# Redistribution of the low-half weight splits between the Pool and Vector engines

A Trainium2 kernel in raw Bass, reviewed for correctness before it was run.

## The reference

~~~python
import numpy as np
import jax
import jax.numpy as jnp
def _softmax(x, axis=-1):
    return jax.nn.softmax(x, axis=axis)
def _gelu(x):
    return jax.nn.gelu(x, approximate=True)
def _silu(x):
    return jax.nn.silu(x)
def _sigmoid(x):
    return jax.nn.sigmoid(x)
def _layernorm(x, axis=-1, eps=1e-05):
    m = jnp.mean(x, axis=axis, keepdims=True)
    v = jnp.var(x, axis=axis, keepdims=True)
    return (x - m) / jnp.sqrt(v + eps)
def _scatter_add(tgt, idx, src, axis=0):
    return tgt.at[idx].add(src)
def _segment_sum(src, seg, n):
    return jax.ops.segment_sum(src, seg, n)
kernel_name = 'mk_rec_standalone_d1_rec_r8_314484'
def setup_inputs(seed: int=0):
    np.random.seed(seed)
    _w = jnp.asarray
    def _rec_inputs():
        import jax
        import jax.numpy as jnp
        _rk = jax.random.key(seed)
        r_white_indices = jnp.stack([jax.random.randint(jax.random.fold_in(jax.random.fold_in(_rk, 1), 0), (2048,), 0, 4476, jnp.int32), jax.random.randint(jax.random.fold_in(jax.random.fold_in(_rk, 1), 1), (2048,), 0, 4476, jnp.int32), jax.random.randint(jax.random.fold_in(jax.random.fold_in(_rk, 1), 2), (2048,), 0, 4476, jnp.int32), jax.random.randint(jax.random.fold_in(jax.random.fold_in(_rk, 1), 3), (2048,), 0, 4476, jnp.int32), jax.random.randint(jax.random.fold_in(jax.random.fold_in(_rk, 1), 4), (2048,), 0, 4476, jnp.int32), jax.random.randint(jax.random.fold_in(jax.random.fold_in(_rk, 1), 5), (2048,), 0, 4476, jnp.int32), jax.random.randint(jax.random.fold_in(jax.random.fold_in(_rk, 1), 6), (2048,), 0, 4476, jnp.int32), jax.random.randint(jax.random.fold_in(jax.random.fold_in(_rk, 1), 7), (2048,), 0, 4476, jnp.int32), jax.random.randint(jax.random.fold_in(jax.random.fold_in(_rk, 1), 8), (2048,), 0, 4476, jnp.int32), jax.random.randint(jax.random.fold_in(jax.random.fold_in(_rk, 1), 9), (2048,), 0, 4476, jnp.int32), jax.random.randint(jax.random.fold_in(jax.random.fold_in(_rk, 1), 10), (2048,), 0, 4476, jnp.int32), jax.random.randint(jax.random.fold_in(jax.random.fold_in(_rk, 1), 11), (2048,), 0, 4476, jnp.int32), jax.random.randint(jax.random.fold_in(jax.random.fold_in(_rk, 1), 12), (2048,), 0, 4476, jnp.int32), jax.random.randint(jax.random.fold_in(jax.random.fold_in(_rk, 1), 13), (2048,), 0, 4476, jnp.int32), jax.random.randint(jax.random.fold_in(jax.random.fold_in(_rk, 1), 14), (2048,), 0, 4476, jnp.int32), jax.random.randint(jax.random.fold_in(jax.random.fold_in(_rk, 1), 15), (2048,), 0, 4476, jnp.int32), jax.random.randint(jax.random.fold_in(jax.random.fold_in(_rk, 1), 16), (2048,), 0, 4476, jnp.int32), jax.random.randint(jax.random.fold_in(jax.random.fold_in(_rk, 1), 17), (2048,), 0, 4476, jnp.int32), jax.random.randint(jax.random.fold_in(jax.random.fold_in(_rk, 1), 18), (2048,), 0, 4476, jnp.int32), jax.random.randint(jax.random.fold_in(jax.random.fold_in(_rk, 1), 19), (2048,), 1, 4476, jnp.int32), jax.random.randint(jax.random.fold_in(jax.random.fold_in(_rk, 1), 20), (2048,), 0, 4476, jnp.int32), jax.random.randint(jax.random.fold_in(jax.random.fold_in(_rk, 1), 21), (2048,), 0, 4476, jnp.int32), jax.random.randint(jax.random.fold_in(jax.random.fold_in(_rk, 1), 22), (2048,), 0, 4476, jnp.int32), jax.random.randint(jax.random.fold_in(jax.random.fold_in(_rk, 1), 23), (2048,), 0, 4476, jnp.int32), jax.random.randint(jax.random.fold_in(jax.random.fold_in(_rk, 1), 24), (2048,), 0, 4476, jnp.int32), jax.random.randint(jax.random.fold_in(jax.random.fold_in(_rk, 1), 25), (2048,), 0, 4476, jnp.int32), jax.random.randint(jax.random.fold_in(jax.random.fold_in(_rk, 1), 26), (2048,), 0, 4476, jnp.int32), jax.random.randint(jax.random.fold_in(jax.random.fold_in(_rk, 1), 27), (2048,), 0, 4476, jnp.int32), jax.random.randint(jax.random.fold_in(jax.random.fold_in(_rk, 1), 28), (2048,), 0, 4476, jnp.int32), jax.random.randint(jax.random.fold_in(jax.random.fold_in(_rk, 1), 29), (2048,), 0, 4476, jnp.int32)], axis=1)
        r_black_indices = jnp.stack([jax.random.randint(jax.random.fold_in(jax.random.fold_in(_rk, 2), 0), (2048,), 0, 4476, jnp.int32), jax.random.randint(jax.random.fold_in(jax.random.fold_in(_rk, 2), 1), (2048,), 0, 4476, jnp.int32), jax.random.randint(jax.random.fold_in(jax.random.fold_in(_rk, 2), 2), (2048,), 0, 4476, jnp.int32), jax.random.randint(jax.random.fold_in(jax.random.fold_in(_rk, 2), 3), (2048,), 0, 4476, jnp.int32), jax.random.randint(jax.random.fold_in(jax.random.fold_in(_rk, 2), 4), (2048,), 0, 4476, jnp.int32), jax.random.randint(jax.random.fold_in(jax.random.fold_in(_rk, 2), 5), (2048,), 0, 4476, jnp.int32), jax.random.randint(jax.random.fold_in(jax.random.fold_in(_rk, 2), 6), (2048,), 0, 4475, jnp.int32), jax.random.randint(jax.random.fold_in(jax.random.fold_in(_rk, 2), 7), (2048,), 0, 4476, jnp.int32), jax.random.randint(jax.random.fold_in(jax.random.fold_in(_rk, 2), 8), (2048,), 0, 4476, jnp.int32), jax.random.randint(jax.random.fold_in(jax.random.fold_in(_rk, 2), 9), (2048,), 0, 4476, jnp.int32), jax.random.randint(jax.random.fold_in(jax.random.fold_in(_rk, 2), 10), (2048,), 0, 4476, jnp.int32), jax.random.randint(jax.random.fold_in(jax.random.fold_in(_rk, 2), 11), (2048,), 0, 4476, jnp.int32), jax.random.randint(jax.random.fold_in(jax.random.fold_in(_rk, 2), 12), (2048,), 0, 4476, jnp.int32), jax.random.randint(jax.random.fold_in(jax.random.fold_in(_rk, 2), 13), (2048,), 0, 4476, jnp.int32), jax.random.randint(jax.random.fold_in(jax.random.fold_in(_rk, 2), 14), (2048,), 0, 4476, jnp.int32), jax.random.randint(jax.random.fold_in(jax.random.fold_in(_rk, 2), 15), (2048,), 0, 4476, jnp.int32), jax.random.randint(jax.random.fold_in(jax.random.fold_in(_rk, 2), 16), (2048,), 0, 4476, jnp.int32), jax.random.randint(jax.random.fold_in(jax.random.fold_in(_rk, 2), 17), (2048,), 0, 4476, jnp.int32), jax.random.randint(jax.random.fold_in(jax.random.fold_in(_rk, 2), 18), (2048,), 0, 4476, jnp.int32), jax.random.randint(jax.random.fold_in(jax.random.fold_in(_rk, 2), 19), (2048,), 0, 4476, jnp.int32), jax.random.randint(jax.random.fold_in(jax.random.fold_in(_rk, 2), 20), (2048,), 0, 4476, jnp.int32), jax.random.randint(jax.random.fold_in(jax.random.fold_in(_rk, 2), 21), (2048,), 0, 4476, jnp.int32), jax.random.randint(jax.random.fold_in(jax.random.fold_in(_rk, 2), 22), (2048,), 0, 4476, jnp.int32), jax.random.randint(jax.random.fold_in(jax.random.fold_in(_rk, 2), 23), (2048,), 0, 4476, jnp.int32), jax.random.randint(jax.random.fold_in(jax.random.fold_in(_rk, 2), 24), (2048,), 0, 4476, jnp.int32), jax.random.randint(jax.random.fold_in(jax.random.fold_in(_rk, 2), 25), (2048,), 0, 4476, jnp.int32), jax.random.randint(jax.random.fold_in(jax.random.fold_in(_rk, 2), 26), (2048,), 0, 4476, jnp.int32), jax.random.randint(jax.random.fold_in(jax.random.fold_in(_rk, 2), 27), (2048,), 0, 4476, jnp.int32), jax.random.randint(jax.random.fold_in(jax.random.fold_in(_rk, 2), 28), (2048,), 0, 4476, jnp.int32), jax.random.randint(jax.random.fold_in(jax.random.fold_in(_rk, 2), 29), (2048,), 0, 4476, jnp.int32)], axis=1)
        return (r_white_indices, r_black_indices)
    r_white_indices, r_black_indices = _rec_inputs()
    def _L0_rec_setup():
        import jax, jax.numpy as jnp
        import numpy as np
        FEATURE_COUNT = 4476
        NUM_ACTIVE = 30
        BATCH = 2048
        HIDDEN = 512
        def _one_hot_features(indices):
            B = indices.shape[0]
            feats = jnp.zeros((B, FEATURE_COUNT), jnp.float32)
            batch_idx = jnp.broadcast_to(jnp.arange(B)[:, None], indices.shape)
            return feats.at[batch_idx, indices].set(1.0)
        key = jax.random.key(seed)
        ks = jax.random.split(key, 8)
        return {'white_indices': jax.random.randint(ks[0], (BATCH, NUM_ACTIVE), 0, FEATURE_COUNT), 'black_indices': jax.random.randint(ks[1], (BATCH, NUM_ACTIVE), 0, FEATURE_COUNT), 'ft_w': jax.random.normal(ks[2], (HIDDEN, FEATURE_COUNT), jnp.float32) * 0.1, 'w1': jax.random.normal(ks[3], (HIDDEN, 2 * HIDDEN), jnp.float32) * 0.1, 'b1': jnp.zeros((HIDDEN,), jnp.float32), 'w2': jax.random.normal(ks[4], (HIDDEN // 2, HIDDEN), jnp.float32) * 0.1, 'b2': jnp.zeros((HIDDEN // 2,), jnp.float32), 'w3': jax.random.normal(ks[5], (HIDDEN // 4, HIDDEN // 2), jnp.float32) * 0.1, 'b3': jnp.zeros((HIDDEN // 4,), jnp.float32), 'wo': jax.random.normal(ks[6], (1, HIDDEN // 4), jnp.float32) * 0.1, 'bo': jnp.zeros((1,), jnp.float32)}
    _L0_rec_all = _L0_rec_setup()
    _L0_rec_in = {k: v for k, v in _L0_rec_all.items() if k in ('ft_w', 'w1', 'b1', 'w2', 'b2', 'w3', 'b3', 'wo', 'bo')}
    del _L0_rec_all
    return {'r_white_indices': r_white_indices, 'r_black_indices': r_black_indices, 'L0_rec_ft_w': _L0_rec_in['ft_w'], 'L0_rec_w1': _L0_rec_in['w1'], 'L0_rec_b1': _L0_rec_in['b1'], 'L0_rec_w2': _L0_rec_in['w2'], 'L0_rec_b2': _L0_rec_in['b2'], 'L0_rec_w3': _L0_rec_in['w3'], 'L0_rec_b3': _L0_rec_in['b3'], 'L0_rec_wo': _L0_rec_in['wo'], 'L0_rec_bo': _L0_rec_in['bo']}
def reference(r_white_indices, r_black_indices, L0_rec_ft_w, L0_rec_w1, L0_rec_b1, L0_rec_w2, L0_rec_b2, L0_rec_w3, L0_rec_b3, L0_rec_wo, L0_rec_bo):
    import jax
    import jax.numpy as jnp
    def _L0_rec_ref(white_indices, black_indices, ft_w, w1, b1, w2, b2, w3, b3, wo, bo):
        import jax, jax.numpy as jnp
        import numpy as np
        FEATURE_COUNT = 4476
        NUM_ACTIVE = 30
        BATCH = 2048
        HIDDEN = 512
        def _one_hot_features(indices):
            B = indices.shape[0]
            feats = jnp.zeros((B, FEATURE_COUNT), jnp.float32)
            batch_idx = jnp.broadcast_to(jnp.arange(B)[:, None], indices.shape)
            return feats.at[batch_idx, indices].set(1.0)
        def transform(idx):
            feats = _one_hot_features(idx)
            return jnp.clip(feats @ ft_w.T, -1.0, 1.0)
        w = transform(white_indices)
        b = transform(black_indices)
        h = jnp.concatenate([w, b], axis=1)
        h = jax.nn.relu(h @ w1.T + b1)
        h = jax.nn.relu(h @ w2.T + b2)
        h = jax.nn.relu(h @ w3.T + b3)
        out = h @ wo.T + bo
        return out.squeeze(-1)
    y = _L0_rec_ref(r_white_indices, r_black_indices, L0_rec_ft_w, L0_rec_w1, L0_rec_b1, L0_rec_w2, L0_rec_b2, L0_rec_w3, L0_rec_b3, L0_rec_wo, L0_rec_bo)
    return y
_drawn_inputs = setup_inputs
def setup_inputs(seed=0):
    import zlib
    import numpy as np
    out = dict(_drawn_inputs(seed))
    spreads = {'L0_rec_b1': (0.0, 0.1), 'L0_rec_b2': (0.0, 0.1), 'L0_rec_b3': (0.0, 0.1)}
    factors = {}
    for name, (base, spread) in spreads.items():
        noise = np.random.default_rng([zlib.crc32(name.encode()), seed]).standard_normal(out[name].shape)
        drawn = base * np.exp(spread * noise) if base else spread * noise
        out[name] = jnp.asarray(drawn.astype(out[name].dtype))
    for name, factor in factors.items():
        out[name] = (out[name] * factor).astype(out[name].dtype)
    return out
~~~

## The kernel before

This version passed the check below.

~~~python
import concourse.bass as bass
from concourse import mybir
from contextlib import ExitStack
SIDES = 2
ACTIVE = 30
FEATURES = 4476
HIDDEN = 512
BATCH = 2048
TILE = 128
HIGHS = -(-FEATURES // TILE)
PADDED = HIGHS * TILE
CHUNK = 512
PAIRS = BATCH // CHUNK
ROWS = 4
CHAINS = 3
GATHERED = CHAINS * TILE // SIDES
COUNTED = CHUNK - GATHERED
QUADS = COUNTED // ROWS
ALL_QUADS = SIDES * PAIRS * QUADS
INDEX_PART = (ALL_QUADS - QUADS) // 2
PAIRS_OF_INDICES = ROWS * ACTIVE
GROUP = 4
GROUPS = QUADS // GROUP
COUNTS = HIGHS * ROWS
COUNT_STRIDE = 256
UNIT_TILES = HIDDEN // TILE
SECTIONS = 5
SECTION = HIGHS // SECTIONS
SECTION_COLUMNS = SECTION * TILE
RING = 5
H1 = 512
H2 = 256
H3 = 128
MAX_FLOAT_EXPONENT_PAIR = 254
SCALED_EXPONENT = 14
def nnue_kernel(nc, indices, gather_indices, code_table, unit_matrix, ft_w, feature_rows, w1, w2, w3, biases, bo, out):
    F32, F16, I32 = mybir.dt.float32, mybir.dt.float16, mybir.dt.int32
    ALU, ACT, AX = mybir.AluOpType, mybir.ActivationFunctionType, mybir.AxisListType
    ctx = ExitStack()
    with ctx:
        def sb(name, shape, dt):
            return ctx.enter_context(nc.sbuf_tensor(name, shape, dt))
        def pb(name, shape, dt):
            return ctx.enter_context(nc.psum_tensor(name, shape, dt))
        def sem(name):
            return ctx.enter_context(nc.semaphore(name))
        weights = sb("weights", [TILE, 2, HIGHS, HIDDEN], F16)
        multihot_region = sb("multihot_region", [TILE, (HIGHS * COUNTED * (SIDES - 1) + 2 * 2 * PADDED)], F16)
        multihot = [multihot_region[:, HIGHS * COUNTED * i:HIGHS * COUNTED * (i + 1)]
                    .rearrange("p (k n) -> p k n", n=COUNTED) for i in range(SIDES)]
        mlp_region = sb("mlp_region", [TILE, 8 * H1 + 4 * H2 + 2 * H3], F32)
        hidden_region = sb("hidden_region", [TILE, H1 // TILE + SIDES * UNIT_TILES, CHUNK], F32)
        hidden1 = hidden_region[:, 0:H1 // TILE, :]
        hidden0 = hidden_region[:, H1 // TILE:, :]
        small_region = sb("small_region", [TILE, 2 * 2 * SECTION_COLUMNS], F16)
        high_hot = sb("high_hot", [PAIRS_OF_INDICES, RING, COUNTS, GROUP], F16)
        low_hot = sb("low_hot", [PAIRS_OF_INDICES, RING, TILE, GROUP], F16)
        high = sb("high", [PAIRS_OF_INDICES, ALL_QUADS], F16)
        low = sb("low", [PAIRS_OF_INDICES, ALL_QUADS], F16)
        codes = sb("codes", [PAIRS_OF_INDICES, COUNTS + TILE, GROUP], F16)
        high_codes = codes[:, 0:COUNTS, :]
        low_codes = codes[:, COUNTS:COUNTS + TILE, :]
        section_largest = sb("section_largest", [TILE, UNIT_TILES, SECTIONS], F32)
        largest = sb("largest", [TILE, UNIT_TILES], F32)
        power = sb("power", [TILE, UNIT_TILES], I32)
        unscale = sb("unscale", [TILE, UNIT_TILES], F32)
        scale = sb("scale", [TILE, UNIT_TILES], F32)
        bias = sb("bias", [TILE, 8], F32)
        bias_out = sb("bias_out", [1, 1], F32)
        listed = sb("listed", [TILE, PAIRS, CHAINS, ACTIVE], I32)
        equal = sb("equal", [TILE, CHAINS, ACTIVE, ACTIVE - 1], F16)
        repeated = sb("repeated", [TILE, CHAINS, ACTIVE], F16)
        rows_wanted = sb("rows_wanted", [TILE, CHAINS, ACTIVE], I32)
        sums = [sb(f"sums{chain}", [TILE, HIDDEN], F32) for chain in range(CHAINS)]
        unit_matrix32 = sb("unit_matrix32", [TILE, TILE], F32)
        hidden_words = hidden_region[:, :, :].rearrange("p k n -> p (k n)")
        stages = [hidden_words[:, hidden_words.shape[1] - PADDED:]]
        stages += [multihot_region[:, HIGHS * COUNTED + 2 * PADDED * i:HIGHS * COUNTED + 2 * PADDED * (i + 1)]
                   .bitcast(F32) for i in range(2)]
        stages += [mlp_region[:, 0:PADDED]]
        w1_sb = mlp_region[:, 0:8 * H1].rearrange("p (k n) -> p k n", n=H1)
        w2_sb = mlp_region[:, 8 * H1:8 * H1 + 4 * H2].rearrange("p (k n) -> p k n", n=H2)
        w3_sb = mlp_region[:, 8 * H1 + 4 * H2:].rearrange("p (k n) -> p k n", n=H3)
        index = hidden_words[0:PAIRS_OF_INDICES, 0:ALL_QUADS].bitcast(I32)
        high_int = hidden_words[0:PAIRS_OF_INDICES, ALL_QUADS:ALL_QUADS + INDEX_PART].bitcast(I32)
        identity_at = hidden_words.shape[1] - PADDED - TILE // 2
        identity = hidden_words[:, identity_at:identity_at + TILE // 2].bitcast(F16)
        assert ALL_QUADS + INDEX_PART <= identity_at and identity_at + TILE // 2 <= H1 // TILE * CHUNK
        split = small_region[:, :].rearrange("p (s h n) -> p s h n", s=2, h=2)
        hidden2 = small_region[:, 0:2 * 2 * CHUNK].bitcast(F32).rearrange("p (k n) -> p k n", n=CHUNK)
        hidden3 = small_region[:, 4 * CHUNK:6 * CHUNK].bitcast(F32)
        scores = hidden2[0:1, 0, :]
        transform_banks = pb("transform", [TILE, 2, CHUNK], F32)
        transform = transform_banks[:, :, 0:COUNTED]
        counts = pb("counts", [TILE, 2, GROUP, COUNT_STRIDE], F32)
        layer = pb("layer", [TILE, 2, CHUNK], F32)
        turned = [layer[:, i, :].bitcast(F16)[:, 0:SECTION_COLUMNS] for i in range(2)]
        index_loaded = sem("index_loaded")
        codes_loaded = sem("codes_loaded")
        identity_loaded = sem("identity_loaded")
        first_stage_loaded = [sem(f"first_stage{s}_loaded") for s in range(SECTIONS)]
        stage_loaded = [None] + [sem(f"stage{m}_loaded") for m in range(1, UNIT_TILES)]
        mlp_loaded = sem("mlp_loaded")
        bias_loaded = sem("bias_loaded")
        pad_cleared = sem("pad_cleared")
        index_steps = sem("index_steps")
        onehots_ready = sem("onehots_ready")
        counted = sem("counted")
        multihot_ready = sem("multihot_ready")
        maxima_found = sem("maxima_found")
        scale_steps = sem("scale_steps")
        listed_loaded = sem("listed_loaded")
        equal_cleared = sem("equal_cleared")
        repeat_steps = sem("repeat_steps")
        rows_ready = sem("rows_ready")
        gathered = [sem(f"gathered{chain}") for chain in range(CHAINS)]
        sums_turned = sem("sums_turned")
        sums_clipped = sem("sums_clipped")
        high_split = sem("high_split")
        low_split = sem("low_split")
        pool_split = sem("pool_split")
        section_scaled = sem("section_scaled")
        high_turned = sem("high_turned")
        low_turned = sem("low_turned")
        high_placed = sem("high_placed")
        low_placed = sem("low_placed")
        transform_done = sem("transform_done")
        transform_read = sem("transform_read")
        hidden0_ready = sem("hidden0_ready")
        layer_done = sem("layer_done")
        layer_read = sem("layer_read")
        stored = sem("stored")
        LAYER_BANKS = H1 // TILE + H2 // TILE + H3 // TILE + 1
        def wait_low_split(engine, n):
            if n > 0:
                engine.wait_ge(low_split, vector_splits(n))
            if n in POOL_SECTIONS:
                engine.wait_ge(pool_split, POOL_SECTIONS.index(n) + 1)
        block = ctx.enter_context(nc.Block())
        @block.sync
        def _(sp):
            sp.dma_start(index, indices).then_inc(index_loaded, 16)
            for s in range(SECTIONS):
                columns = slice(s * SECTION_COLUMNS, min((s + 1) * SECTION_COLUMNS, FEATURES))
                sp.dma_start(stages[0][:, columns], ft_w[0:TILE, columns]).then_inc(first_stage_loaded[s], 16)
            for m in range(1, UNIT_TILES):
                sp.dma_start(stages[m][:, 0:FEATURES], ft_w[m * TILE:(m + 1) * TILE, :])\
                    .then_inc(stage_loaded[m], 16)
            sp.dma_start(listed[:, :, :, :], gather_indices).then_inc(listed_loaded, 16)
            sp.wait_ge(high_split, UNIT_TILES * SECTIONS)
            wait_low_split(sp, UNIT_TILES * SECTIONS - 1)
            sp.dma_start(w1_sb, w1).then_inc(mlp_loaded, 16)
            sp.dma_start(w2_sb, w2).then_inc(mlp_loaded, 16)
            sp.dma_start(w3_sb, w3).then_inc(mlp_loaded, 16)
            with sp.Fori(0, PAIRS) as pair:
                sp.wait_ge(layer_read, LAYER_BANKS * pair + LAYER_BANKS)
                sp.dma_start(out[0:1, bass.ds(pair * CHUNK, CHUNK)], scores).then_inc(stored, 16)
            sp.wait_ge(stored, 16 * PAIRS)
        @block.gpsimd
        def _(pool):
            for stage in stages:
                nc.gpsimd.memset(stage[:, FEATURES:PADDED], 0.0).then_inc(pad_cleared, 1)
            nc.gpsimd.memset(equal[:, :, :, :], 0.0).then_inc(equal_cleared, 1)
            nc.gpsimd.memset(unit_matrix32[:, :], 0.0).then_inc(equal_cleared, 1)
            pool.wait_ge(equal_cleared, 2)
            nc.gpsimd.affine_select(out=unit_matrix32[:, :], in_=unit_matrix32[:, :], compare_op=ALU.not_equal,
                                    fill=1.0, base=0, pattern=[[-1, TILE]], channel_multiplier=1)\
                .then_inc(equal_cleared, 1)
            for i, n in enumerate(POOL_SECTIONS):
                m, s = divmod(n, SECTIONS)
                section = stages[m][:, s * SECTION_COLUMNS:(s + 1) * SECTION_COLUMNS]
                pool.wait_ge(high_split, n + 1)
                nc.gpsimd.tensor_scalar(section, section, scale[:, m:m + 1], 1.0, ALU.mult, ALU.mult)\
                    .then_inc(section_scaled, 1)
                pool.wait_ge(section_scaled, i + 1)
                if n >= 2:
                    pool.wait_ge(low_turned, n - 1)
                nc.gpsimd.tensor_tensor(split[:, n % 2, 1, :], section, split[:, n % 2, 0, :],
                                        ALU.subtract).then_inc(pool_split, 1)
            with pool.Fori(0, PAIRS) as pair:
                pool.wait_ge(rows_ready, pair + 1)
                for j in range(ACTIVE):
                    for chain in range(CHAINS):
                        if j:
                            pool.wait_ge(gathered[chain], 16 * ACTIVE * pair + 16 * j)
                        pool.nop(nofuse=True)
                        nc.gpsimd.indirect_dma_start(
                            out=sums[chain][:, :], out_offset=None, in_=feature_rows,
                            in_offset=bass.IndirectOffsetOnAxis(ap=rows_wanted[:, chain, j:j + 1], axis=0),
                            compute_op=ALU.add if j else ALU.bypass).then_inc(gathered[chain], 16)
        @block.vector
        def _(dve):
            def split_indices(part, first, size):
                quads = slice(first, first + size)
                to = slice(0, size)
                nc.vector.tensor_scalar(high_int[:, to], index[:, quads], 7, None,
                                        ALU.arith_shift_right).then_inc(index_steps, 1)
                dve.wait_ge(index_steps, 3 * part + 1)
                nc.vector.tensor_copy(high[:, quads], high_int[:, to]).then_inc(index_steps, 1)
                dve.wait_ge(index_steps, 3 * part + 2)
                nc.vector.scalar_tensor_tensor(out=low[:, quads], in0=high[:, quads], scalar=-float(TILE),
                                               in1=index[:, quads], op0=ALU.mult, op1=ALU.add)\
                    .then_inc(index_steps, 1)
                dve.wait_ge(index_steps, 3 * part + 3)
            def compare(group, slot, ring_full=True):
                if ring_full:
                    dve.wait_ge(counted, group - (RING - 1))
                quads = bass.ds(group * GROUP, GROUP)
                nc.vector.tensor_tensor(
                    high_hot[:, slot, :, :], high_codes,
                    high[:, quads].unsqueeze(1).to_broadcast([PAIRS_OF_INDICES, COUNTS, GROUP]), ALU.is_equal)
                nc.vector.tensor_tensor(
                    low_hot[:, slot, :, :], low_codes,
                    low[:, quads].unsqueeze(1).to_broadcast([PAIRS_OF_INDICES, TILE, GROUP]), ALU.is_equal)\
                    .then_inc(onehots_ready, 1)
            def section_maximum(m, s):
                if m == 0:
                    dve.wait_ge(first_stage_loaded[s], 16)
                else:
                    dve.wait_ge(stage_loaded[m], 16)
                dve.wait_ge(pad_cleared, m + 1)
                nc.vector.tensor_reduce(section_largest[:, m, s:s + 1],
                                        stages[m][:, s * SECTION_COLUMNS:(s + 1) * SECTION_COLUMNS], AX.X,
                                        ALU.max, apply_absolute_value=True).then_inc(maxima_found, 1)
            def weight_scale(m):
                dve.wait_ge(maxima_found, SECTIONS * (m + 1))
                column = slice(m, m + 1)
                nc.vector.tensor_reduce(largest[:, column], section_largest[:, m, :], AX.X, ALU.max)\
                    .then_inc(scale_steps, 1)
                dve.wait_ge(scale_steps, 4 * m + 1)
                nc.vector.tensor_scalar(power[:, column], largest[:, column].bitcast(I32), 0xFF << 23, None,
                                        ALU.bitwise_and).then_inc(scale_steps, 1)
                dve.wait_ge(scale_steps, 4 * m + 2)
                nc.vector.tensor_scalar(unscale[:, column].bitcast(I32), power[:, column],
                                        float((SCALED_EXPONENT + 1) << 23), float(SCALED_EXPONENT << 23),
                                        ALU.max, ALU.subtract).then_inc(scale_steps, 1)
                dve.wait_ge(scale_steps, 4 * m + 3)
                nc.vector.tensor_scalar(scale[:, column].bitcast(I32), unscale[:, column].bitcast(I32),
                                        -1.0, float(MAX_FLOAT_EXPONENT_PAIR << 23),
                                        ALU.mult, ALU.add).then_inc(scale_steps, 1)
                dve.wait_ge(scale_steps, 4 * m + 4)
            def split_low(n):
                m, s = divmod(n, SECTIONS)
                if n in POOL_SECTIONS:
                    return
                dve.wait_ge(high_split, n + 1)
                if n >= 2:
                    dve.wait_ge(low_turned, n - 1)
                nc.vector.scalar_tensor_tensor(
                    out=split[:, n % 2, 1, :], in0=stages[m][:, s * SECTION_COLUMNS:(s + 1) * SECTION_COLUMNS],
                    scalar=scale[:, m:m + 1], in1=split[:, n % 2, 0, :],
                    op0=ALU.mult, op1=ALU.subtract).then_inc(low_split, 1)
            def place_low(n):
                m, s = divmod(n, SECTIONS)
                dve.wait_ge(low_turned, n + 1)
                nc.vector.tensor_copy(weights[:, 1, s * SECTION:(s + 1) * SECTION, m * TILE:(m + 1) * TILE],
                                      turned[1].rearrange("p (k n) -> p k n", n=TILE))\
                    .then_inc(low_placed, 1)
            def find_rows(pair):
                for d in range(1, ACTIVE):
                    last = nc.vector.tensor_tensor(
                        equal[:, :, d:ACTIVE, d - 1], listed[:, bass.ds(pair, 1), :, d:ACTIVE].squeeze(1),
                        listed[:, bass.ds(pair, 1), :, 0:ACTIVE - d].squeeze(1), ALU.is_equal)
                last.then_inc(repeat_steps, 1)
                dve.wait_ge(repeat_steps, 2 * pair + 1)
                nc.vector.tensor_reduce(repeated[:, :, :], equal[:, :, :, :], AX.X, ALU.max)\
                    .then_inc(repeat_steps, 1)
                dve.wait_ge(repeat_steps, 2 * pair + 2)
                nc.vector.scalar_tensor_tensor(
                    out=rows_wanted[:, :, :], in0=repeated[:, :, :], scalar=float(FEATURES),
                    in1=listed[:, bass.ds(pair, 1), :, :].squeeze(1), op0=ALU.mult, op1=ALU.max)\
                    .then_inc(rows_ready, 1)
            def clip_sums(pair):
                for chain in range(CHAINS):
                    dve.wait_ge(sums_turned, CHAINS * pair + chain + 1)
                    if chain < SIDES:
                        to = hidden0[:, UNIT_TILES * chain:UNIT_TILES * (chain + 1), COUNTED:COUNTED + TILE]
                        units = layer[:, chain, :].rearrange("p (m n) -> p m n", n=TILE)
                    else:
                        to = hidden0[:, :, COUNTED + TILE:CHUNK].rearrange("p (s m) n -> p s m n", s=SIDES)
                        units = transform_banks[:, 0, :].rearrange("p (m s n) -> p s m n", s=SIDES, m=UNIT_TILES)
                    nc.vector.tensor_scalar(to, units, 1.0, -1.0, ALU.min, ALU.max).then_inc(sums_clipped, 1)
            def clip(unit_tile, bank, row, m):
                dve.wait_ge(transform_done, unit_tile + 1)
                nc.vector.tensor_scalar(hidden0[:, row, 0:COUNTED], transform[:, bank, :],
                                        unscale[:, bass.ds(m, 1)], 1.0, ALU.mult, ALU.min)\
                    .then_inc(transform_read, 1)
                dve.wait_ge(transform_read, unit_tile + 1)
                nc.vector.tensor_scalar(hidden0[:, row, 0:COUNTED], hidden0[:, row, 0:COUNTED], -1.0, None, ALU.max)\
                    .then_inc(hidden0_ready, 1)
            dve.wait_ge(index_loaded, 16)
            split_indices(0, 0, QUADS)
            dve.wait_ge(codes_loaded, 16)
            for g in range(EARLY_GROUPS):
                compare(g, g % RING, g >= RING)
                for section in EARLY_MAXIMA.get(g, ()):
                    section_maximum(0, section)
            weight_scale(0)
            for g in extra_groups():
                compare(g, g % RING)
            split_low(0)
            for s in range(SECTIONS):
                if s + 1 < SECTIONS:
                    split_low(s + 1)
                for g in second_groups(s):
                    compare(g, g % RING)
                if s > 0:
                    place_low(s - 1)
            for s in range(SECTIONS):
                for g in third_groups(s):
                    compare(g, g % RING)
                section_maximum(1, s)
                if s == LAST_PLACED_AT:
                    place_low(SECTIONS - 1)
            weight_scale(1)
            split_low(SECTIONS)
            dve.wait_ge(listed_loaded, 16)
            dve.wait_ge(equal_cleared, 1)
            for g in first_chunk_groups(0):
                compare(GROUPS + g, g % RING)
            for n in range(UNIT_TILES * SECTIONS):
                m, s = divmod(n, SECTIONS)
                if n == ROWS_AT:
                    find_rows(0)
                for section in LATER_MAXIMA.get(n, ()):
                    section_maximum(*section)
                    if section[1] == SECTIONS - 1:
                        weight_scale(section[0])
                for t in turned_after(n):
                    if t + 1 < UNIT_TILES * SECTIONS:
                        split_low(t + 1)
                if n + 1 < UNIT_TILES * SECTIONS:
                    for g in first_chunk_groups(n + 1):
                        compare(GROUPS + g, g % RING)
                for t in turned_after(n):
                    place_low(t)
                if n == SECTIONS - 1:
                    split_indices(1, QUADS, INDEX_PART)
                    split_indices(2, QUADS + INDEX_PART, INDEX_PART)
                if s == SECTIONS - 1:
                    clip(m, m % 2, m, m)
            def products_of(chunk, side):
                with dve.Fori(0, UNIT_TILES // 2) as half:
                    for parity in range(2):
                        m = 2 * half + parity
                        for j in range(TILE_GROUPS * parity, TILE_GROUPS * (parity + 1)):
                            compare(GROUPS * chunk + GROUPS + 2 * TILE_GROUPS * half + j, j % RING)
                        clip(UNIT_TILES * chunk + m, parity, UNIT_TILES * side + m, m)
            with dve.Fori(0, PAIRS - 1) as pair:
                products_of(2 * pair + 1, 1)
                clip_sums(pair)
                find_rows(pair + 1)
                products_of(2 * pair + 2, 0)
            for m in range(UNIT_TILES):
                clip(UNIT_TILES * (2 * PAIRS - 1) + m, m % 2, UNIT_TILES + m, m)
            clip_sums(PAIRS - 1)
        @block.scalar
        def _(act):
            act.dma_start(codes[:, :, :], code_table).then_inc(codes_loaded, 16)
            act.dma_start(identity, unit_matrix).then_inc(identity_loaded, 16)
            act.dma_start(bias[:, :], biases).then_inc(bias_loaded, 16)
            act.dma_start(bias_out[:, :], bo).then_inc(bias_loaded, 16)
            def place_multihot(group, bank, quad_columns, side):
                act.wait_ge(counted, group + 1)
                nc.scalar.activation(
                    multihot[side][:, :, quad_columns].rearrange("p h (q b) -> p h q b", b=ROWS),
                    counts[:, bank, :, 0:COUNTS].rearrange("p q (h b) -> p h q b", b=ROWS),
                    ACT.Sign).then_inc(multihot_ready, 1)
            def split_high(n):
                m, s = divmod(n, SECTIONS)
                if s == 0:
                    act.wait_ge(scale_steps, 4 * m + 4)
                if n >= 2:
                    wait_low_split(act, n - 2)
                    act.wait_ge(high_turned, n - 1)
                columns = slice(s * SECTION_COLUMNS, (s + 1) * SECTION_COLUMNS)
                nc.scalar.activation(split[:, n % 2, 0, :], stages[m][:, columns], ACT.Copy,
                                     scale=scale[:, m:m + 1]).then_inc(high_split, 1)
            def place_high(n):
                m, s = divmod(n, SECTIONS)
                act.wait_ge(high_turned, n + 1)
                nc.scalar.activation(weights[:, 0, s * SECTION:(s + 1) * SECTION, m * TILE:(m + 1) * TILE],
                                     turned[0].rearrange("p (k n) -> p k n", n=TILE), ACT.Copy)\
                    .then_inc(high_placed, 1)
            def columns_of(g):
                return slice(g * GROUP * ROWS, (g + 1) * GROUP * ROWS)
            def columns_at(g):
                return bass.ds(g * (GROUP * ROWS), GROUP * ROWS)
            for g in range(EARLY_GROUPS):
                place_multihot(g, g % 2, columns_of(g), 0)
            split_high(0)
            split_high(1)
            for s in range(SECTIONS):
                place_high(s)
                if s + 2 < SECTIONS:
                    split_high(s + 2)
                for g in second_groups(s):
                    place_multihot(g, g % 2, columns_of(g), 0)
            for s in range(SECTIONS):
                for g in third_groups(s):
                    place_multihot(g, g % 2, columns_of(g), 0)
            split_high(SECTIONS)
            split_high(SECTIONS + 1)
            for n in range(UNIT_TILES * SECTIONS):
                groups = first_chunk_groups(n)
                if groups and groups[0] == 0:
                    wait_low_split(act, 3 * SECTIONS - 1)
                for g in groups:
                    place_multihot(GROUPS + g, g % 2, columns_of(g), 1)
                for t in turned_after(n):
                    place_high(t)
                    if t + 2 < UNIT_TILES * SECTIONS:
                        split_high(t + 2)
            def place_groups(first_group, side):
                with act.Fori(0, UNIT_TILES // 2) as half:
                    for j in range(2 * TILE_GROUPS):
                        g = 2 * TILE_GROUPS * half + j
                        place_multihot(first_group + g, j % 2, columns_at(g), side)
            def relu_bank(pair, bank_number, to):
                act.wait_ge(layer_done, LAYER_BANKS * pair + bank_number + 1)
                nc.scalar.activation(to, layer[:, bank_number % 2, :], ACT.Relu,
                                     bias=bias[:, bank_number:bank_number + 1]).then_inc(layer_read, 1)
            def relu_layers(pair):
                for t in range(H1 // TILE):
                    relu_bank(pair, t, hidden1[:, t, :])
                for t in range(H2 // TILE):
                    relu_bank(pair, 4 + t, hidden2[:, t, :])
                relu_bank(pair, 6, hidden3)
            def score(pair):
                act.wait_ge(layer_done, LAYER_BANKS * pair + LAYER_BANKS)
                nc.scalar.activation(scores, layer[0:1, 1, :], ACT.Identity, bias=bias_out[:, :])\
                    .then_inc(layer_read, 1)
            act.wait_ge(bias_loaded, 32)
            with act.Fori(0, PAIRS - 1) as pair:
                place_groups(GROUPS * (2 * pair + 2), 0)
                relu_layers(pair)
                place_groups(GROUPS * (2 * pair + 3), 1)
                score(pair)
                act.wait_ge(stored, 16 * pair + 16)
            relu_layers(PAIRS - 1)
            score(PAIRS - 1)
        @block.tensor
        def _(pe):
            def count(group, slot, bank, first=False):
                pe.wait_ge(onehots_ready, group + 1)
                if not first:
                    pe.wait_ge(multihot_ready, group - 1)
                for q in range(GROUP):
                    last = nc.tensor.matmul(counts[:, bank, q, 0:COUNTS], low_hot[:, slot, :, q],
                                            high_hot[:, slot, :, q], start=True, stop=True)
                last.then_inc(counted, 1)
            def turn(n):
                for part, was_placed, was_turned in ((0, high_placed, high_turned), (1, low_placed, low_turned)):
                    if part == 0:
                        pe.wait_ge(high_split, n + 1)
                    else:
                        wait_low_split(pe, n)
                    if n:
                        pe.wait_ge(was_placed, n)
                    for k in range(SECTION):
                        last = nc.tensor.transpose(turned[part][:, k * TILE:(k + 1) * TILE],
                                                   split[:, n % 2, part, k * TILE:(k + 1) * TILE],
                                                   identity)
                    last.then_inc(was_turned, 1)
            def multiply(side, units, bank, s, positions=slice(0, COUNTED), between=()):
                between = list(between)
                for k in range(s * SECTION, (s + 1) * SECTION):
                    for part in range(2):
                        last = nc.tensor.matmul(transform[:, bank, positions], weights[:, part, k, units],
                                                multihot[side][:, k, positions],
                                                start=(k == 0 and part == 0),
                                                stop=(k == HIGHS - 1 and part == 1))
                    if between and (k - s * SECTION) % 2 == 1:
                        count(*between.pop(0))
                for group in between:
                    count(*group)
                return last
            for g in range(EARLY_GROUPS):
                count(g, g % RING, g % 2, first=g < 2)
            pe.wait_ge(identity_loaded, 16)
            first_half = slice(0, COUNTED // 2)
            second_half = slice(COUNTED // 2, COUNTED)
            def multiply_first_half(s):
                if s == 0:
                    pe.wait_ge(multihot_ready, GROUPS // 2)
                pe.wait_ge(high_placed, s + 1)
                pe.wait_ge(low_placed, s + 1)
                multiply(0, slice(0, TILE), 0, s, first_half, [(g, g % RING, g % 2) for g in third_groups(s)])
            for s in range(SECTIONS):
                turn(s)
                for g in second_groups(s):
                    count(g, g % RING, g % 2)
                if s >= SECTIONS - HALF_FROM:
                    multiply_first_half(s - (SECTIONS - HALF_FROM))
            for s in range(HALF_FROM, SECTIONS):
                multiply_first_half(s)
            pe.wait_ge(multihot_ready, GROUPS)
            for n in range(UNIT_TILES * SECTIONS):
                m, s = divmod(n, SECTIONS)
                if m >= 2 and s == 0:
                    pe.wait_ge(transform_read, m - 1)
                if m > 0:
                    pe.wait_ge(high_placed, n + 1)
                    pe.wait_ge(low_placed, n + 1)
                last = multiply(0, slice(m * TILE, (m + 1) * TILE), m % 2, s,
                                slice(0, COUNTED) if m > 0 else second_half,
                                [(GROUPS + g, g % RING, g % 2) for g in first_chunk_groups(n)])
                if s == SECTIONS - 1:
                    last.then_inc(transform_done, 1)
                for t in turned_after(n):
                    turn(t)
            def multiply_chunk(chunk, side):
                with pe.Fori(0, UNIT_TILES // 2) as half:
                    pe.wait_ge(multihot_ready, GROUPS * chunk + GROUPS)
                    for parity in range(2):
                        m = 2 * half + parity
                        pe.wait_ge(transform_read, UNIT_TILES * chunk + m - 1)
                        counts_made = 0
                        for s in range(SECTIONS):
                            last = multiply(side, bass.ds(m * TILE, TILE), parity, s)
                            if s == SECTIONS - 1:
                                last.then_inc(transform_done, 1)
                            while counts_made < TILE_GROUPS * (s + 1) // SECTIONS:
                                j = TILE_GROUPS * parity + counts_made
                                count(GROUPS * chunk + GROUPS + 2 * TILE_GROUPS * half + j, j % RING, j % 2)
                                counts_made += 1
            def dense(pair, bank_number, weight, activation, inputs_ready, before):
                tiles = len(weight)
                pe.wait_ge(inputs_ready, before)
                for k in range(tiles):
                    if k == tiles - 1:
                        pe.wait_ge(inputs_ready, before + 1)
                    last = nc.tensor.matmul(layer[:, bank_number % 2, :], weight[k], activation[:, k, :],
                                            start=(k == 0), stop=(k == tiles - 1))
                last.then_inc(layer_done, 1)
            def turn_sums(pair):
                for chain in range(CHAINS):
                    pe.wait_ge(gathered[chain], 16 * ACTIVE * pair + 16 * ACTIVE)
                    if chain == 2:
                        pe.wait_ge(transform_read, SIDES * UNIT_TILES * (pair + 1) - 1)
                    bank = layer[:, chain, :] if chain < 2 else transform_banks[:, 0, :]
                    for m in range(UNIT_TILES):
                        last = nc.tensor.transpose(bank[:, m * TILE:(m + 1) * TILE],
                                                   sums[chain][:, m * TILE:(m + 1) * TILE], unit_matrix32[:, :])
                    last.then_inc(sums_turned, 1)
            def later_layers(pair):
                banks = LAYER_BANKS * pair
                pe.wait_ge(sums_clipped, CHAINS * pair + CHAINS)
                for t in range(H1 // TILE):
                    if t >= 2:
                        pe.wait_ge(layer_read, banks + t - 1)
                    dense(pair, t, [w1_sb[:, k, t * TILE:(t + 1) * TILE] for k in range(SIDES * UNIT_TILES)],
                          hidden0, hidden0_ready, SIDES * UNIT_TILES * pair + 7)
                for t in range(H2 // TILE):
                    if t == 1:
                        pe.wait_ge(layer_read, banks + 4)
                    dense(pair, 4 + t, [w2_sb[:, k, t * TILE:(t + 1) * TILE] for k in range(H1 // TILE)],
                          hidden1, layer_read, banks + 3)
                dense(pair, 6, [w3_sb[:, k, :] for k in range(H2 // TILE)], hidden2, layer_read, banks + 5)
            def output_layer(pair):
                pe.wait_ge(layer_read, LAYER_BANKS * pair + 7)
                nc.tensor.matmul(layer[0:1, 1, :], bias[:, 7:8], hidden3, start=True, stop=True)\
                    .then_inc(layer_done, 1)
            pe.wait_ge(mlp_loaded, 48)
            pe.wait_ge(equal_cleared, 3)
            pe.wait_ge(bias_loaded, 32)
            with pe.Fori(0, PAIRS - 1) as pair:
                multiply_chunk(2 * pair + 1, 1)
                turn_sums(pair)
                later_layers(pair)
                multiply_chunk(2 * pair + 2, 0)
                output_layer(pair)
            pe.wait_ge(layer_read, LAYER_BANKS * (PAIRS - 1))
            pe.wait_ge(multihot_ready, GROUPS * SIDES * PAIRS)
            for m in range(UNIT_TILES):
                pe.wait_ge(transform_read, UNIT_TILES * (SIDES * PAIRS - 1) + m - 1)
                for s in range(SECTIONS):
                    last = multiply(1, slice(m * TILE, (m + 1) * TILE), m % 2, s)
                last.then_inc(transform_done, 1)
            turn_sums(PAIRS - 1)
            later_layers(PAIRS - 1)
            output_layer(PAIRS - 1)
TILE_GROUPS = GROUPS // UNIT_TILES
assert 2 * TILE_GROUPS % RING == 0
EARLY_GROUPS = 8
LATE_GROUPS = EARLY_GROUPS + 2 * SECTIONS
POOL_SECTIONS = (0, 2, 4, 6)
def vector_splits(n):
    return n + 1 - sum(p <= n for p in POOL_SECTIONS)
EARLY_MAXIMA = {3: (0, 1), 4: (2,), 5: (3, 4)}
LATER_MAXIMA = {n: ((2 + n // SECTIONS, n % SECTIONS),) for n in range(2 * SECTIONS)}
ROWS_AT = 0
LAST_PLACED_AT = 3
def extra_groups():
    return ()
def second_groups(s):
    return range(EARLY_GROUPS + 2 * s, EARLY_GROUPS + 2 * s + 2)
def third_groups(s):
    if s < HALF_FROM:
        return range(0)
    rest, steps, s = GROUPS - LATE_GROUPS, SECTIONS - HALF_FROM, s - HALF_FROM
    return range(LATE_GROUPS + rest * s // steps, LATE_GROUPS + rest * (s + 1) // steps)
HALF_FROM = 3
def turned_after(n):
    def through(n):
        return max(SECTIONS, min(UNIT_TILES * SECTIONS, n + 3 + (n >= 7) + (n >= 9)))
    return range(through(n - 1), through(n))
def first_chunk_groups(n):
    first, last = 11, UNIT_TILES * SECTIONS
    if n < first:
        return range(0)
    return range(GROUPS * (n - first) // (last - first), GROUPS * (n - first + 1) // (last - first))
def kernel(**inputs):
    import numpy as np
    import concourse.bacc as bacc
    from concourse.bass_utils import run_bass_kernel_spmd
    def counted(name):
        a = np.asarray(inputs[name]).reshape(PAIRS, CHUNK, ACTIVE)[:, :COUNTED]
        a = a.reshape(PAIRS, QUADS, ROWS, ACTIVE)
        return a.transpose(2, 3, 0, 1).reshape(PAIRS_OF_INDICES, PAIRS, QUADS)
    def gathered(name):
        return np.asarray(inputs[name]).reshape(PAIRS, CHUNK, ACTIVE)[:, COUNTED:].transpose(1, 0, 2)
    white, black = gathered("r_white_indices"), gathered("r_black_indices")
    chains = [white[:TILE], black[:TILE], np.concatenate([white[TILE:], black[TILE:]])]
    def both(side):
        return np.ascontiguousarray(np.stack([side("r_white_indices"), side("r_black_indices")], axis=2))
    def tiled(name):
        a = np.asarray(inputs["L0_rec_" + name]).T
        return np.ascontiguousarray(a.reshape(-1, TILE, a.shape[1]).transpose(1, 0, 2))
    def columns(name):
        return np.asarray(inputs["L0_rec_" + name]).reshape(-1, TILE).T
    owner = np.arange(PAIRS_OF_INDICES)[:, None, None] // ACTIVE
    high_codes = np.where(np.arange(ROWS)[None, None, :] == owner, np.arange(HIGHS)[None, :, None], -1)
    low_codes = np.broadcast_to(np.arange(TILE), (PAIRS_OF_INDICES, TILE))
    codes = np.concatenate([high_codes.reshape(PAIRS_OF_INDICES, COUNTS), low_codes], axis=1)
    arrays = {
        "indices": both(counted).reshape(PAIRS_OF_INDICES, ALL_QUADS),
        "gather_indices": np.ascontiguousarray(np.stack(chains, axis=2)),
        "codes": np.repeat(codes[:, :, None], GROUP, axis=2).astype(np.float16),
        "identity": np.eye(TILE, dtype=np.float16),
        "ft_w": np.ascontiguousarray(inputs["L0_rec_ft_w"]),
        "feature_rows": np.pad(np.asarray(inputs["L0_rec_ft_w"]).T, ((0, 1), (0, 0))),
        "w1": tiled("w1"), "w2": tiled("w2"), "w3": tiled("w3"),
        "biases": np.ascontiguousarray(np.concatenate(
            [columns("b1"), columns("b2"), columns("b3"), columns("wo")], axis=1)),
        "bo": np.asarray(inputs["L0_rec_bo"]).reshape(1, 1),
    }
    nc = bacc.Bacc("TRN2", target_bir_lowering=False, num_devices=1)
    args = {name: nc.dram_tensor(f"{name}_dram", a.shape, mybir.dt.from_np(a.dtype), kind="ExternalInput").ap()
            for name, a in arrays.items()}
    out = nc.dram_tensor("scores_dram", (1, BATCH), mybir.dt.float32, kind="ExternalOutput").ap()
    nnue_kernel(nc, *args.values(), out)
    result = run_bass_kernel_spmd(nc, [{f"{name}_dram": a for name, a in arrays.items()}], core_ids=[0])
    return result.results[0]["scores_dram"].reshape(BATCH)
~~~

## The change

The feature-transform weights are split into a high and a low fp16 half, section by section, and each half is transposed by TensorE into `weights`. Some low-half sections are computed on Pool, as listed in `POOL_SECTIONS`, and the rest on the Vector engine. The change gives the first section to the Vector engine, which does it in one fused `scalar_tensor_tensor` instead of two Pool instructions. The aim is to start the first transposes sooner, with waits and counts still derived from `POOL_SECTIONS` and `vector_splits`.

~~~diff
--- before.py
+++ after.py
@@ -583,9 +583,9 @@
 TILE_GROUPS = GROUPS // UNIT_TILES
 assert 2 * TILE_GROUPS % RING == 0
 EARLY_GROUPS = 8
 LATE_GROUPS = EARLY_GROUPS + 2 * SECTIONS
-POOL_SECTIONS = (0, 2, 4, 6)
+POOL_SECTIONS = (2, 4, 6)
 def vector_splits(n):
     return n + 1 - sum(p <= n for p in POOL_SECTIONS)
 EARLY_MAXIMA = {3: (0, 1), 4: (2,), 5: (3, 4)}
 LATER_MAXIMA = {n: ((2 + n // SECTIONS, n % SECTIONS),) for n in range(2 * SECTIONS)}
~~~

## The check

The check is the build for the chip, then a run in the instruction-level simulator with its race detector on. The run must end, and the outputs must be finite and agree with the reference within bounds. The ways it can end:

A. it passes
B. a data race: two accesses to the same memory (SBUF, PSUM or DRAM) that nothing orders, a PSUM bank conflict among them
C. a semaphore race: a wait that different increments can meet, or an increment or clear that is not ordered with a wait and can change what the wait sees
D. deadlock or hang: instructions wait on each other for ever, whether the build finds the cycle, the simulator stops, or the run times out
E. NaN or inf turns up in an output or on the way
F. wrong values: finite, but they differ from the reference by more than the check allows
G. a read of memory that was never written or still holds another tile's data, or an access out of bounds
H. the build refuses the kernel: no space, an operand or instruction that the hardware rules do not allow, or a check of the builder such as low-precision accumulation
I. the chip stops the program with an error

## The review, before the run

**Constants.** `HIGHS` is 35 and `SECTIONS` is 5, so `SECTION` is 7 and each section is 896 columns. There are 20 sections. With three on Pool, `low_split` receives 17 increments and `pool_split` 3.

**Counts for n ≥ 1.** `vector_splits` gives 2 for n=1, 2 for n=2, 3 for n=3, 3 for n=4, 4 for n=5, 4 for n=6 and 17 for n=19. These match DVE's issue order 0, 1, 3, 5, 7 and so on. SP's wait before loading `w1` asks for 17, which is reached. `POOL_SECTIONS.index(n) + 1` gives 1, 2, 3 for 2, 4, 6, and `section_scaled` follows `i + 1`. These are safe.

**Section 0, the least trusted place.** `wait_low_split` reads:
`if n > 0: engine.wait_ge(low_split, vector_splits(n))`
`if n in POOL_SECTIONS: ...`

Before the change, n=0 was a Pool section. `vector_splits(0)` was 0, so skipping that wait cost nothing, and the second branch waited for `pool_split >= 1`. Now `vector_splits(0)` is 1, but the `n > 0` guard still skips the wait and 0 is no longer in `POOL_SECTIONS`. The call emits no wait at all.

It is called with 0 in two places.

1. PE, `turn(0)`, part 1. PE waits for `high_split >= 1`, does seven transposes of the high half, then transposes `split[:, 0, 1, ...]`. `if n:` also skips the `was_placed` wait. The writer is DVE's `split_low(0)`, which starts on the same `high_split >= 1`. Nothing orders DVE's write with PE's read.
   - DVE's instruction has an fp32 input and 896 elements. At one element per cycle at 0.96 GHz that is about 930 ns plus fixed cost.
   - Seven 128-column transposes at the cold 1.2 GHz rate take about 750 ns, and less when warm.
   - The low-half transposes can therefore begin while DVE is still writing. The accesses may overlap in time as well as lacking an edge.
   - `small_region` has no earlier writer at that slot, so bytes read too early would be NaN fill.

2. ACT, `split_high(2)`. `wait_low_split(act, 0)` is empty, leaving `high_turned >= 1`, which PE signals after the high half only. ACT then overwrites `split[:, 0, 0, :]`, which DVE's `split_low(0)` reads as `in1`. `place_high(0)` in between makes an overlap less likely but adds no edge from DVE.

A third pair follows. Pool's section 2 writes `split[:, 0, 1, :]` after `high_split >= 3` and `low_turned >= 1`. Neither now implies that DVE's section 0 write has finished.

No other path closes the gap. The first wait that covers DVE's section 0 is PE's `low_split >= 2` in `turn(1)`, after the unordered read. `low_turned` is incremented by the very transposes that were not held back.

**Other parts checked.**
- Deadlock: `split_low(0)` waits only for `high_split >= 1`. ACT produces that after `scale_steps >= 4`, which DVE has already issued in `weight_scale(0)`. There is no cycle.
- `scale` is read after the `scale_steps` wait inside `weight_scale`.
- `stages[0]` section 0 is no longer scaled in place by Pool. DVE multiplies by `scale` itself, so the arithmetic is equivalent.
- Later writes to `hidden0` over `stages[0]` are on DVE, far behind `split_low(0)`, with `low_turned` waits between.
- PSUM: `turned[0]` and `turned[1]` use separate `layer` banks, and `place_low(0)` waits for `low_turned >= 1`. This is unchanged.
- Build: the DVE instruction for section 0 has the same form as those for sections 1 and 3. There are no new shapes or dtypes.
- The `Fori` loops, the gathers and the MLP do not depend on `POOL_SECTIONS`.

The race detector should report `split` in `small_region`, DVE write against PE read.

Chances: A 3%, B 85%, C 2%, D 1%, E 4%, F 1%, G 3%, H 0.5%, I 0.5%.

Forecast: B.

## The result

The version failed with a data race.

~~~text
RaceCondition: Single-core race (core 0)
READ(small_region) without proper synchronization with prior op WRITE(small_region) which is DVE instruction #29, but this READ is only synchronized with DVE instructions through #28.
Prior Instruction I-683 : DVE TensorScalarPtr wait:S[high_split]>=1 out=[dt.float16@small_region_set+896:[[3584, 128], [1, 896]]] in=[dt.float32@hidden_region_set+1664:[[6144, 128], [1, 896]], dt.float32@scale_set:[[4, 128], [1, 1]], dt.float16@small_region_set:[[3584, 128], [1, 896]]] op0=AluOpType.mult reverse0=False op1=AluOpType.subtract reverse1=False apply_transpose=False is_tensor_scalar_addr=False is_scalar_tensor_tensor=True is_tensor_tensor_scan=False negate_second_output=False  update:S[low_split]++1
Current Instruction I-2307 :  PE Matmult out=[dt.float16@layer_set+1024:[[2048, 128], [1, 128]]] in=[dt.float16@hidden_region_set+3200:[[12288, 128], [1, 128]], dt.float16@small_region_set+896:[[3584, 128], [1, 128]]] start_tensor_calc=True stop_tensor_calc=True is_transpose=True tile_size=(128, 128) tile_position=(0, 0) 
~~~

## The repair

A later version passed the same check. Against the failing version:

~~~diff
--- before.py
+++ after.py
@@ -257,6 +257,9 @@
                                       turned[1].rearrange("p (k n) -> p k n", n=TILE))\
                     .then_inc(low_placed, 1)
             def find_rows(pair):
+                if isinstance(pair, int):
+                    dve.wait_ge(listed_loaded, 16)
+                    dve.wait_ge(equal_cleared, 1)
                 for d in range(1, ACTIVE):
                     last = nc.vector.tensor_tensor(
                         equal[:, :, d:ACTIVE, d - 1], listed[:, bass.ds(pair, 1), :, d:ACTIVE].squeeze(1),
@@ -300,6 +303,8 @@
                 compare(g, g % RING)
             split_low(0)
             for s in range(SECTIONS):
+                if ROWS_AT == s - 20:
+                    find_rows(0)
                 if s + 1 < SECTIONS:
                     split_low(s + 1)
                 for g in second_groups(s):
@@ -307,6 +312,8 @@
                 if s > 0:
                     place_low(s - 1)
             for s in range(SECTIONS):
+                if ROWS_AT == s - 10:
+                    find_rows(0)
                 for g in third_groups(s):
                     compare(g, g % RING)
                 section_maximum(1, s)
@@ -314,8 +321,6 @@
                     place_low(SECTIONS - 1)
             weight_scale(1)
             split_low(SECTIONS)
-            dve.wait_ge(listed_loaded, 16)
-            dve.wait_ge(equal_cleared, 1)
             for g in first_chunk_groups(0):
                 compare(GROUPS + g, g % RING)
             for n in range(UNIT_TILES * SECTIONS):
@@ -584,12 +589,12 @@
 assert 2 * TILE_GROUPS % RING == 0
 EARLY_GROUPS = 8
 LATE_GROUPS = EARLY_GROUPS + 2 * SECTIONS
-POOL_SECTIONS = (2, 4, 6)
+POOL_SECTIONS = (0, 2, 4)
 def vector_splits(n):
     return n + 1 - sum(p <= n for p in POOL_SECTIONS)
 EARLY_MAXIMA = {3: (0, 1), 4: (2,), 5: (3, 4)}
 LATER_MAXIMA = {n: ((2 + n // SECTIONS, n % SECTIONS),) for n in range(2 * SECTIONS)}
-ROWS_AT = 0
+ROWS_AT = -18
 LAST_PLACED_AT = 3
 def extra_groups():
     return ()
~~~

## Which parts matter

Each of these was run through the same check:

- only the part of the repair at lines 260 to 260 (from `for d in range(1, ACTIVE):`) of the failing version: failed with a data race, as before
- only the part of the repair at lines 303 to 303 (from `if s + 1 < SECTIONS:`) of the failing version: failed with a data race, as before
- only the part of the repair at lines 310 to 310 (from `for g in third_groups(s):`) of the failing version: failed with a data race, as before
- only the part of the repair at lines 317 to 318 (from `dve.wait_ge(listed_loaded, 16)`) of the failing version: failed with a data race, as before
- only the part of the repair at lines 587 to 587 (from `POOL_SECTIONS = (2, 4, 6)`) of the failing version: passed the check
- only the part of the repair at lines 592 to 592 (from `ROWS_AT = 0`) of the failing version: failed with a data race, as before

## Why

**Fault.** The change takes section 0 off Pool with `POOL_SECTIONS = (2, 4, 6)`. The helper that waits for a low half still assumes section 0 belongs to Pool:

`if n > 0:`
`    engine.wait_ge(low_split, vector_splits(n))`
`if n in POOL_SECTIONS:`

Before the change, `vector_splits(0)` was 0, so skipping the first wait lost nothing, and the second branch waited for `pool_split` to reach 1. After it, `vector_splits(0)` is 1, but the guard skips that wait, and 0 is no longer in the tuple. `wait_low_split(engine, 0)` emits nothing.

**How the message comes about.** The write waits on `S[high_split]>=1` and updates `S[low_split]++1`. In `split_low(n)` the wait value is `n + 1`, so this is `split_low(0)`. Its output starts at element 896 of `small_region`, which is `split[:, 0, 1, :]`.

The read is a PE transpose of 128 elements from the same offset: an even section, part 1, `k` = 0. `turn(0)` is the only such place with no wait. From `turn(2)` on, PE waits for `low_split` to reach at least 2.

The number 28 can be counted on DVE. There are 3 instructions in `split_indices`, 16 in eight `compare` calls, 5 section maxima and 4 in `weight_scale(0)`, which makes 28, so `split_low(0)` is #29. This takes waits as unnumbered and counting from 1. ACT waits for `scale_steps` to reach 4 before `split_high(0)`, and PE waits for the `high_split` that follows. PE therefore knows DVE through #28. The last wait before DVE #29 and the last wait before PE's low-half transposes are both on `high_split`, and nothing orders one with the other.

**Repair.** The line `POOL_SECTIONS = (0, 2, 4)` passed alone, and every other part run alone kept the race. With 0 back in the tuple, `split_low(0)` returns early on DVE and Pool writes the low half. `wait_low_split(engine, 0)` again waits for `pool_split` to reach 1. That is a real edge, so this race is cured and not merely hidden. The counts still agree: DVE now makes 17 splits, and `vector_splits(6)` is 4, matching DVE's sections 1, 3, 5 and 6.

The `find_rows` waits, the two new call sites, the removed waits and `ROWS_AT = -18` reschedule the row search. They have nothing to do with this fault.

The repair leaves the helper as it was, so any tuple without 0 would bring the gap back. By the code, a change that would close the gap with section 0 left on DVE is to write the guard as `if vector_splits(n) > 0:` (not run).

**Not settled.** The tool stopped at one pair. By the code, two more pairs lack an edge in the failing version. ACT's `split_high(2)` overwrites `split[:, 0, 0, :]`, which `split_low(0)` reads. Pool's section 2 writes `split[:, 0, 1, :]` after `low_turned` reaches 1, which in the failing version does not imply that DVE's section 0 write has finished. No message shown reports either. Nor is it shown whether the values would have come out wrong.

## On a chip

It could do harm: the Trainium skill's architecture overview says the engines run in parallel, synchronise only through semaphores, and that unsynchronised access to the same memory is a real hazard. PE could transpose low-half bytes that DVE had not yet written, and `place_low(0)` could then copy wrong weights into `weights`. Whether it would happen on a given run depends on timing; no chip run is shown.

## The review in hindsight

The review was right, with the letter and the pair the tool named. The deciding step was evaluating the helper at n=0 under the new tuple: "`vector_splits(0)` is 1, but the `n > 0` guard still skips the wait and 0 is no longer in `POOL_SECTIONS`. The call emits no wait at all." It then followed that empty call to `turn(0)` and to `split_high(2)`.

One statement is inaccurate. It says "The first wait that covers DVE's section 0 is PE's `low_split >= 2` in `turn(1)`". Between `turn(0)` and `turn(1)` PE runs `count` for `second_groups(0)`, groups 8 and 9. `count(8)` waits for `onehots_ready` to reach 9, which DVE signals from `compare(8)`, issued after `split_low(0)`. The tool counts synchronisation as a prefix of DVE's instructions, so that earlier wait already covers #29. It still comes after the unordered read, so the forecast does not change.

## What to carry to other kernels

When a constant moves work from one engine to another, evaluate every helper that picks the semaphore at its boundary index, here n=0, and write down which wait it emits. A guard such as `if n > 0` may be correct only because the first item belonged to a particular engine. Check that each producer's increment is covered by a wait, direct or by way of another engine, ahead of each later read or overwrite of the memory concerned, and not only that the totals agree.
